# Forward pass of a four-layer graph neural network over 3125 nodes

A Trainium2 kernel in raw Bass, and a series of changes to it. Each change is traced through the code, then its result is given.

The 53125 edges are padded to 416 tiles of 128, taken four tiles to a group, so each pass has 104 groups walked as 26 trips over 4 slots. In `sum_pass` the sync engine loads indices, place lines and node windows, GPSIMD gathers source rows, VectorE builds one-hot matrices, TensorE expands windows and sums rows in PSUM, and VectorE adds each tile into `aggT`. In `max_pass` TensorE turns the rows, VectorE runs a segmented maximum scan, TensorE turns the result back and places it, and ScalarE copies it into `outT`. Each slot has its own DMA semaphores, counted 16 per transfer. Event semaphores, given a start of `CREDIT` = 4, count groups or tiles, and `ready`, `freed` and `tiles_before` turn a group into the count that must be reached.

## The inputs

The reference program's inputs, by name, type and shape:

~~~text
x: float32 [3125, 256]
src: int32 [53125]
dst: int32 [53125]
edge_attr_96: float32 [53125, 96]
edge_weight1: float32 [53125, 1]
L0_gnn_W_msg: float32 [512, 256]
L0_gnn_b_msg: float32 [256]
L0_gnn_W_upd: float32 [512, 256]
L0_gnn_b_upd: float32 [256]
L0_gnn_gamma: float32 [256]
L0_gnn_beta: float32 [256]
L1_gnn_u: float32 [8, 64]
L1_gnn_W1: float32 [608, 1024]
L1_gnn_b1: float32 [1024]
L1_gnn_W2: float32 [1024, 256]
L1_gnn_b2: float32 [256]
L2_gnn_Wc: float32 [256, 240]
L2_gnn_Wp: float32 [64, 16]
L2_gnn_attn_src: float32 [1, 4, 64]
L2_gnn_attn_dst: float32 [1, 4, 64]
L2_gnn_pos_attn_src: float32 [1, 4, 16]
L2_gnn_pos_attn_dst: float32 [1, 4, 16]
L2_gnn_att_comb: float32 [4, 2]
L3_gnn_W_pool: float32 [256, 256]
L3_gnn_b_pool: float32 [256]
L3_gnn_W_self: float32 [256, 256]
L3_gnn_b_self: float32 [256]
L3_gnn_W_neigh: float32 [256, 256]
L3_gnn_b_neigh: float32 [256]
~~~

## The kernel

This version passes the check below. Parts that the changes do not touch are left out, as marked.

~~~python
from contextlib import ExitStack
import concourse.bass as bass
from concourse import mybir
F32 = mybir.dt.float32
BF16 = mybir.dt.bfloat16
I32 = mybir.dt.int32
ALU = mybir.AluOpType
ACT = mybir.ActivationFunctionType
P = 128
N = 3125
E = 53125
D = 256
NT = 125
NB = N // NT
WN = N + P
TG = 4
GE = TG * P
SLOTS = 4
T = -(-E // (GE * SLOTS)) * TG * SLOTS
NG = T // TG
NI = NG // SLOTS
RQ = 4
RT = T // RQ
FULL = E // P
REST = E - FULL * P
AF = 96
U = 64
HID = 1024
H = 4
HD = 64
POS = 16
CD = D - POS
CREDIT = SLOTS
FLT = 3.3895313892515355e38
EPS = 1e-5
BANK = 512
CH = 500
CHUNKS = [(c, min(CH, N - c)) for c in range(0, N, CH)]
def ready(i, s):
    return i * SLOTS + (s + 1 + CREDIT)
def freed(i, s, buffers):
    return i * SLOTS + (s + 1 + CREDIT - buffers)
def tiles_before(i, s, t):
    return i * (SLOTS * TG) + (s * TG + t + CREDIT)
def hold(eng, sem, value, least=1):
    value = value if isinstance(value, int) else eng.to_reg(value)
    eng.wait_ge(sem, least)
    eng.wait_ge(sem, value)
def pipelined(eng, stages):
    for g in range(-max(ahead for _, ahead in stages), 0):
        for stage, ahead in stages:
            if g + ahead >= 0:
                stage(0, g + ahead)
    with eng.Fori(0, NI - 1) as i:
# ... lines 55 to 62 left out
class Kernel:
# ... lines 64 to 70 left out
        self.window_in = [sem(f"window_in{s}") for s in range(SLOTS)]
    def sem(self, name):
        return self.ctx.enter_context(self.nc.semaphore(name))
    def sb(self, name, shape, dt=F32, ctx=None):
        return (ctx or self.ctx).enter_context(self.nc.sbuf_tensor(name, shape, dt))
    def ps(self, name, shape, ctx):
        size = 1
        for n in shape[1:]:
            size *= n
        banks = ctx.enter_context(self.nc.psum_tensor(name, [shape[0], -(-size // BANK) * BANK], F32))
        flat = banks[:, 0:size]
        if len(shape) == 3:
            return flat.rearrange("p (a b) -> p a b", a=shape[1])
        if len(shape) == 4:
            return flat.rearrange("p (a b c) -> p a b c", a=shape[1], b=shape[2])
        return flat
    def landed(self, semaphores, i, s, transfers=1):
        sem = semaphores[s]
        return sem, i * (16 * transfers) + (self.before.get(sem.name, 0) + 16 * transfers)
    def pass_over(self, semaphores, transfers=1, more=()):
        for s, sem in enumerate(semaphores):
            self.before[sem.name] = self.before.get(sem.name, 0) + 16 * (transfers * NI + (s in more))
    def bases(self, engine, i, s):
        _, values = self.nc.values_load_multi_w_load_instructions(
            self.base[0:1, bass.ds(i * (SLOTS * TG) + s * TG, TG)], engines=[engine], min_val=0, max_val=N - 1,
            skip_runtime_bounds_check_because="destinations are node numbers")
        return values
    def prepare(self):
# ... lines 99 to 113 left out
        self.place_line = nc.dram_tensor("place_line", [T * P], BF16).ap()
        self.mask_line = nc.dram_tensor("mask_line", [T * P], BF16).ap()
        loads, constants, chain = self.sem("prep_loads"), self.sem("prep_constants"), self.sem("prep_chain")
        clears, pe, stores = self.sem("prep_clears"), self.sem("prep_transposed"), self.sem("prep_stores")
        with ExitStack() as ctx:
            def tmp(name, shape, dt=F32):
                return self.sb(name, shape, dt, ctx)
            raw = {k: tmp(k, [RT, RQ, P], I32) for k in ("src_rows", "dst_rows")}
# ... lines 122 to 152 left out
            with nc.Block() as block:
                @block.gpsimd
                def _(pool):
                    nc.gpsimd.iota(self.columns[:], pattern=[[1, P]], base=0, channel_multiplier=0,
                                   allow_small_or_imprecise_dtypes=True).then_inc(constants, 1)
                    nc.gpsimd.iota(self.partition[:], pattern=[[0, 1]], base=0, channel_multiplier=1,
                                   allow_small_or_imprecise_dtypes=True).then_inc(constants, 1)
                @block.vector
                def _(dve):
# ... lines 162 to 175 left out
                    link(nc.vector.tensor_scalar(self.ident[:], self.columns[:], self.partition[:, 0:1], None,
                                                 ALU.is_equal))
                    dve.wait_ge(loads, 16 * len(transfers))
                    link(nc.vector.tensor_copy(src_f[:], raw["src_rows"][:]))
                    link(nc.vector.tensor_copy(dst_f[:], raw["dst_rows"][:]))
# ... lines 181 to 202 left out
                def _(t):
                    t.wait_ge(chain, lines_made)
                    for k, rows in enumerate((src_f, rel, rel_end, w_rows)):
                        for q in range(RQ):
                            last = nc.tensor.transpose(psT[k][:, q * RT:(q + 1) * RT], rows[:, q, :],
                                                       self.ident[0:RT, 0:RT])
                        last.then_inc(pe, 1)
                @block.sync
                def _(sp):
                    sp.wait_ge(clears, 5)
                    for tile, src in transfers:
                        sp.dma_start(tile, src, allow_slow_non_contiguous=True).then_inc(loads, 16)
                    sp.wait_ge(chain, lines_made)
                    sp.dma_start(self.mask_line.rearrange("(q r c) -> r q c", r=RT, c=P), mask[:]).then_inc(stores, 16)
                    sp.dma_start(self.place_line.rearrange("(q r c) -> r q c", r=RT, c=P), rel16[:]).then_inc(stores, 16)
                    sp.wait_ge(stores, 32)
    def normalize(self, name):
# ... lines 220 to 222 left out
        with ExitStack() as ctx:
# ... lines 224 to 229 left out
            with nc.Block() as block:
                @block.vector
                def _(dve):
# ... lines 233 to 244 left out
                    for b in range(NB):
                        dve.wait_ge(turned, b + 1)
                        nc.vector.tensor_copy(self.hT[:, :, b * NT:(b + 1) * NT], ps[b % 2][:, :, 0:NT]).then_inc(kept, 1)
                @block.scalar
                def _(act):
                    act.wait_ge(chain, 2 * NB + 1)
                    nc.scalar.activation(sd[:], sd[:], ACT.Sqrt).then_inc(root, 1)
                    act.wait_ge(rstd, 1)
                    for b in range(NB):
                        nc.scalar.activation(self.h[:, b, :], self.x[:, b, :], ACT.Relu, scale=rs[:, b:b + 1],
                                             bias=nm[:, b:b + 1]).then_inc(made, 1)
                @block.tensor
                def _(t):
                    for b in range(NB):
                        t.wait_ge(made, b + 1)
                        if b >= 2:
                            t.wait_ge(kept, b - 1)
                        for k in range(2):
                            last = nc.tensor.transpose(ps[b % 2][:, k, 0:NT], self.h[:, b, k * P:(k + 1) * P],
                                                       self.ident[0:NT, 0:NT])
                        last.then_inc(turned, 1)
    def clear(self, name, tile):
        with self.nc.Block() as block:
            @block.gpsimd
            def _(pool):
                self.nc.gpsimd.memset(tile[:], 0.0)
    def start_events(self, engine, events):
        for event in events:
            engine.sem_inc(event, CREDIT)
    def sum_pass(self, name, table, width, window_table, window_width, attention):
# ... lines 275 to 277 left out
        with ExitStack() as ctx:
# ... lines 279 to 287 left out
            ps_sum = self.ps(f"{name}_ps_sum", [P, TG, 2, P], ctx)
            ps_den = self.ps(f"{name}_ps_den", [P, TG, P], ctx)
            with nc.Block() as block:
                @block.sync
                def _(sp):
                    def fetch(i, s):
                        hold(sp, ev["summed"], freed(i, s, SLOTS))
                        sp.dma_start(index[:, s, :], self.source[:, bass.ds(i * (SLOTS * TG) + s * TG, TG)]
                                     ).then_inc(self.index_in[s], 16)
                        hold(sp, ev["one_hots"], freed(i, s, SLOTS))
                        sp.dma_start(line[:, s, :], self.place_line[bass.ds(i * (SLOTS * GE) + s * GE, GE)]
                                     .partition_broadcast(P)).then_inc(self.line_in[s], 16)
                        hold(sp, ev["expanded"], freed(i, s, SLOTS))
                        for t, base in enumerate(self.bases(mybir.EngineType.SP, i, s)):
                            sp.dma_start(window[:, s, t, :], window_table[bass.ds(base, P), :]
                                         ).then_inc(self.window_in[s], 16)
                    pipelined(sp, [(fetch, 0)])
                @block.gpsimd
                def _(pool):
                    def gather(i, s):
                        hold(pool, *self.landed(self.index_in, i, s), least=16)
                        for t in range(TG):
                            nc.gpsimd.indirect_dma_start(
                                rows[:, s, t, :], None, table,
                                bass.IndirectOffsetOnAxis(ap=index[:, s, t:t + 1], axis=0)
                            ).then_inc(self.rows_in[s], 16)
                    pipelined(pool, [(gather, 0)])
                @block.vector
                def _(dve):
                    self.start_events(dve, [ev["one_hots"], ev["added"], ev["logit"], ev["tile_added"]])
                    def one_hots(i, s):
                        dve.wait_ge(ev["summed"], freed(i, s, SLOTS))
                        dve.wait_ge(*self.landed(self.line_in, i, s))
                        nc.vector.tensor_scalar(by_node[:, s, :], line[:, s, :], self.partition[:, 0:1], None,
                                                ALU.is_equal)
                        place = self.place[:, bass.ds(i * (SLOTS * TG) + s * TG, TG)]
                        nc.vector.tensor_tensor(by_edge[:, s, :, :],
                                                self.columns[:].unsqueeze(1).to_broadcast([P, TG, P]),
                                                place.unsqueeze(2).to_broadcast([P, TG, P]),
                                                ALU.is_equal).then_inc(ev["one_hots"], 1)
                    def add(i, s):
                        dve.wait_ge(ev["expanded"], ready(i, s))
                        dve.wait_ge(*self.landed(self.rows_in, i, s, TG))
                        nc.vector.tensor_tensor(rows[:, s, :, :], ps_window[:], rows[:, s, :, :],
                                                ALU.add).then_inc(ev["added"], 1)
                    def make_logit(i, s):
                        dve.wait_ge(ev["expanded"], ready(i, s))
                        dve.wait_ge(*self.landed(self.rows_in, i, s, TG))
                        b = s % 2
                        step = lambda k: (i * (2 * SLOTS) + (2 * s + k + CREDIT))
                        dve.wait_ge(ev["weighed"], freed(i, s, 2))
                        nc.vector.tensor_tensor(logit[:, b, :, :], rows[:, s, :, D:D + H], ps_window[:, :, 0:H],
                                                ALU.add).then_inc(ev["logit"], 1)
# ... lines 341 to 347 left out
                    def weigh(i, s):
                        dve.wait_ge(ev["exps"], ready(i, s))
                        b = s % 2
                        for t in range(TG):
# ... lines 352 to 354 left out
                                exps[:, b, t, :].unsqueeze(2).to_broadcast([P, H, HD]), ALU.mult)
                        last.then_inc(ev["weighed"], 1)
                    def accumulate(i, s):
                        bases = self.bases(mybir.EngineType.DVE, i, s)
                        dve.wait_ge(ev["summed"], ready(i, s))
                        for t, base in enumerate(bases):
                            dve.wait_ge(ev["tile_added"], tiles_before(i, s, t))
                            if attention:
                                den = self.denomT[:, bass.ds(base, P)]
                                nc.vector.tensor_tensor(den, den, ps_den[0:H, t, :], ALU.add)
                            at = self.aggT[:, :, bass.ds(base, P)]
                            nc.vector.tensor_tensor(at, at, ps_sum[:, t, :, :], ALU.add).then_inc(ev["tile_added"], 1)
                    if attention:
                        self.start_events(dve, [ev["weighed"]])
# ... lines 369 to 372 left out
                def _(act):
                    def relu(i, s):
                        act.wait_ge(ev["added"], ready(i, s))
                        nc.scalar.activation(rows[:, s, :, :], rows[:, s, :, :], ACT.Relu).then_inc(ev["weighed"], 1)
                    def exp(i, s):
                        act.wait_ge(ev["added"], ready(i, s))
                        act.wait_ge(ev["summed"], freed(i, s, 2))
                        nc.scalar.activation(exps[:, s % 2, :, :], logit[:, s % 2, :, :],
                                             ACT.Exp).then_inc(ev["exps"], 1)
                    self.start_events(act, [ev["exps"]] if attention else [ev["weighed"]])
                    pipelined(act, [(exp if attention else relu, 0)])
                @block.tensor
                def _(pe):
                    self.start_events(pe, [ev["expanded"], ev["summed"]])
                    def expand(i, s):
                        pe.wait_ge(ev["one_hots"], ready(i, s))
                        pe.wait_ge(*self.landed(self.window_in, i, s, TG))
                        pe.wait_ge(ev["added"], freed(i, s, 1))
                        for t in range(TG):
                            last = nc.tensor.matmul(ps_window[:, t, :], by_node[:, s, t * P:(t + 1) * P],
                                                    window[:, s, t, :], start=True, stop=True)
                        last.then_inc(ev["expanded"], 1)
                    def gather_sums(i, s):
                        pe.wait_ge(ev["weighed"], ready(i, s))
                        pe.wait_ge(ev["tile_added"], tiles_before(i, s, 0))
                        for t in range(TG):
                            if attention:
                                nc.tensor.matmul(ps_den[0:H, t, :], exps[:, s % 2, t, :], by_edge[:, s, t, :],
                                                 start=True, stop=True)
                            for k in range(2):
                                last = nc.tensor.matmul(ps_sum[:, t, k, :], rows[:, s, t, k * P:(k + 1) * P],
                                                        by_edge[:, s, t, :], start=True, stop=True)
                        last.then_inc(ev["summed"], 1)
                    pipelined(pe, [(expand, 2), (gather_sums, 0)])
        self.pass_over(self.index_in)
# ... lines 408 to 410 left out
    def max_pass(self, name, blocks, outT, table=None, weighted=False, sums=None):
# ... lines 412 to 416 left out
        with ExitStack() as ctx:
# ... lines 418 to 426 left out
            ps_placed = self.ps(f"{name}_ps_placed", [bw, TG, nk, P], ctx)
            ps_sums = self.ps(f"{name}_ps_sums", [bw, TG, 2, P], ctx) if sums is not None else None
            with nc.Block() as block:
                @block.sync
                def _(sp):
                    def mask(i, s):
                        hold(sp, ev["scanned"], freed(i, s, SLOTS))
                        sp.dma_start(line[:, s, :], self.mask_line[bass.ds(i * (SLOTS * GE) + s * GE, GE)]
                                     .partition_broadcast(P)).then_inc(self.line_in[s], 16)
                    def fetch_index(i, s):
                        hold(sp, ev["turned"], freed(i, s, SLOTS))
                        sp.dma_start(index[:, s, :], self.source[:, bass.ds(i * (SLOTS * TG) + s * TG, TG)]
                                     ).then_inc(self.index_in[s], 16)
                        mask(i, s)
                    def fetch_attributes(i, s):
                        hold(sp, ev["placed"], freed(i, s, SLOTS))
                        if isinstance(i, int) and i == NI - 1 and s == SLOTS - 1:
                            left = FULL - (NG - 1) * TG
                            src = self.a["edge_attr_96"]
                            sp.dma_start(rows[:, s, 0:left, :], src[(FULL - left) * P:FULL * P, :].rearrange(
                                "(t p) f -> p t f", p=P)).then_inc(self.index_in[s], 16)
                            sp.dma_start(rows[0:REST, s, left, :], src[FULL * P:E, :]).then_inc(self.index_in[s], 16)
                        else:
                            sp.dma_start(rows[:, s, :, :], self.a["edge_attr_96"][
                                bass.ds(i * (SLOTS * GE) + s * GE, GE), :].rearrange("(t p) f -> p t f", p=P)
                            ).then_inc(self.index_in[s], 16)
                        mask(i, s)
                    pipelined(sp, [(fetch_index if table is not None else fetch_attributes, 0)])
                if table is not None:
                    @block.gpsimd
                    def _(pool):
                        def gather(i, s):
                            hold(pool, *self.landed(self.index_in, i, s), least=16)
                            for t in range(TG):
                                nc.gpsimd.indirect_dma_start(
                                    rows[:, s, t, :], None, table,
                                    bass.IndirectOffsetOnAxis(ap=index[:, s, t:t + 1], axis=0)
                                ).then_inc(self.rows_in[s], 16)
                        pipelined(pool, [(gather, 0)])
                def rows_landed(eng, i, s):
                    if table is not None:
                        eng.wait_ge(*self.landed(self.rows_in, i, s, TG))
                    else:
                        sem, value = self.landed(self.index_in, i, s)
                        last = isinstance(i, int) and i == NI - 1 and s == SLOTS - 1
                        eng.wait_ge(sem, value + 16 if last else value)
                @block.scalar
                def _(act):
# ... lines 475 to 481 left out
                    def keep(i, s):
                        act.wait_ge(ev["back"], ready(i, s))
                        act.wait_ge(ev["placed"], freed(i, s, SLOTS))
                        nc.scalar.copy(by_edge[:, s, :, :], ps_back[:]).then_inc(ev["kept"], 1)
                    def store(i, s):
                        bases = self.bases(mybir.EngineType.Activation, i, s)
                        act.wait_ge(ev["placed"], ready(i, s))
                        for t, base in enumerate(bases):
                            act.wait_ge(ev["stored"], tiles_before(i, s, t))
                            nc.scalar.copy(outT[:, :, bass.ds(base, P)], ps_placed[:, t, :, :]
                                           ).then_inc(ev["stored"], 1)
                    pipelined(act, ([(weigh, 3)] if weighted else []) + [(keep, 1), (store, 0)])
                @block.vector
                def _(dve):
                    self.start_events(dve, [ev["ends"]] + ([ev["tile_added"]] if sums is not None else []))
                    def run_scan(i, s):
                        dve.wait_ge(ev["placed"], freed(i, s, SLOTS))
                        place = self.place_end[:, bass.ds(i * (SLOTS * TG) + s * TG, TG)]
                        first_hots = nc.vector.tensor_tensor(
# ... lines 501 to 507 left out
                        first_hots.then_inc(ev["ends"], 1)
                        dve.wait_ge(*self.landed(self.line_in, i, s))
                        dve.wait_ge(ev["turned"], ready(i, s))
                        dve.wait_ge(ev["back"], freed(i, s, 2))
                        dve.wait_ge(ev["scanned"], freed(i, s, 1))
                        for k in range(nk):
                            last = nc.vector.tensor_tensor_scan(
                                scan[:, s % 2, k, :], line[0:bw, s, :], ps_turned[k][:],
                                scan[:, 1 - s % 2, k, GE - 1:GE], ALU.min, ALU.max)
                        last.then_inc(ev["scanned"], 1)
                    def accumulate(i, s):
                        bases = self.bases(mybir.EngineType.DVE, i, s)
                        dve.wait_ge(ev["placed"], ready(i, s))
                        for t, base in enumerate(bases):
                            dve.wait_ge(ev["tile_added"], tiles_before(i, s, t))
                            at = sums[:, :, bass.ds(base, P)]
                            nc.vector.tensor_tensor(at, at, ps_sums[:, t, :, :], ALU.add).then_inc(ev["tile_added"], 1)
                    nc.vector.memset(scan[:, 1, :, GE - 1:GE], 0.0).then_inc(ev["scanned"], CREDIT)
                    pipelined(dve, [(run_scan, 1)] + ([(accumulate, 0)] if sums is not None else []))
                @block.tensor
                def _(pe):
                    self.start_events(pe, [ev["turned"], ev["back"], ev["placed"]])
                    def turn(i, s):
                        if weighted:
                            pe.wait_ge(ev["weighed"], ready(i, s))
                        else:
                            rows_landed(pe, i, s)
                        pe.wait_ge(ev["scanned"], freed(i, s, 1))
                        for k in range(nk):
                            for t in range(TG):
                                last = nc.tensor.transpose(ps_turned[k][:, t * P:(t + 1) * P],
                                                           rows[:, s, t, k * bw:(k + 1) * bw], self.ident[:])
                        last.then_inc(ev["turned"], 1)
                    def turn_back(i, s):
                        hold(pe, ev["scanned"], ready(i, s))
                        hold(pe, ev["kept"], freed(i, s, 1))
                        for t in range(TG):
                            for k in range(nk):
                                last = nc.tensor.transpose(ps_back[:, t, k * bw:(k + 1) * bw],
                                                           scan[:, s % 2, k, t * P:(t + 1) * P],
                                                           self.ident[0:bw, 0:bw])
                        last.then_inc(ev["back"], 1)
                    def put(i, s):
                        pe.wait_ge(ev["kept"], ready(i, s))
                        pe.wait_ge(ev["ends"], ready(i, s))
                        pe.wait_ge(ev["stored"], tiles_before(i, s, 0))
                        if sums is not None:
                            pe.wait_ge(ev["tile_added"], tiles_before(i, s, 0))
                        for t in range(TG):
                            if sums is not None:
                                nc.tensor.matmul(ps_sums[:, t, 0, :], rows[:, s, t, :], every[:, s, t, :],
                                                 start=True, stop=True)
                                nc.tensor.matmul(ps_sums[:, t, 1, :], self.ones[:, 0:bw], every[:, s, t, :],
                                                 start=True, stop=True)
                            for k in range(nk):
                                last = nc.tensor.matmul(ps_placed[:, t, k, :], by_edge[:, s, t, k * bw:(k + 1) * bw],
                                                        ends[:, s, t, :], start=True, stop=True)
                        last.then_inc(ev["placed"], 1)
                    pipelined(pe, [(turn, 2), (turn_back, 1), (put, 0)])
        self.pass_over(self.line_in)
# ... lines 568 to 574 left out
    def message_tables(self):
        nc, a = self.nc, self.a
        self.source_table = nc.dram_tensor("message_source_table", [N, D], F32).ap()
        self.window_table = nc.dram_tensor("message_window_table", [WN, D], F32).ap()
        loads, made, copied, biased, stores, clear = (self.sem(f"msg_{k}") for k in (
            "loads", "made", "copied", "biased", "stores", "clear"))
        with ExitStack() as ctx:
            w = self.sb("msg_w", [P, 2, 2 * D], ctx=ctx)
            bias = self.sb("msg_bias", [NT, D], ctx=ctx)
            out = self.sb("msg_out", [NT, NB, 2 * D], ctx=ctx)
            zero = self.sb("msg_zero", [P, D], ctx=ctx)
            ps_source = [self.ps(f"msg_ps_source{k}", [NT, D], ctx) for k in range(2)]
            ps_window = [self.ps(f"msg_ps_window{k}", [NT, D], ctx) for k in range(2)]
            with nc.Block() as block:
                @block.sync
                def _(sp):
                    for half in range(2):
                        sp.dma_start(w[:, :, half * D:(half + 1) * D],
                                     a["L0_gnn_W_msg"][half * D:(half + 1) * D, :].rearrange("(k p) n -> p k n", p=P)
                                     ).then_inc(loads, 16)
                    sp.dma_start(bias[:], self.row(a["L0_gnn_b_msg"])).then_inc(loads, 16)
                    sp.wait_ge(clear, 1)
                    sp.dma_start(self.window_table[N:WN, :], zero[:]).then_inc(stores, 16)
                    for b in range(NB):
                        sp.wait_ge(copied, b + 1)
                        sp.dma_start(self.source_table[b * NT:(b + 1) * NT, :], out[:, b, 0:D]).then_inc(stores, 16)
                        sp.wait_ge(biased, b + 1)
                        sp.dma_start(self.window_table[b * NT:(b + 1) * NT, :], out[:, b, D:2 * D]).then_inc(stores, 16)
                    sp.wait_ge(stores, 16 * (2 * NB + 1))
                @block.gpsimd
                def _(pool):
                    nc.gpsimd.memset(zero[:], 0.0).then_inc(clear, 1)
                    nc.gpsimd.memset(self.aggT[:], 0.0)
                @block.tensor
                def _(pe):
                    pe.wait_ge(loads, 48)
                    for b in range(NB):
                        if b >= 2:
                            pe.wait_ge(copied, b - 1)
                            pe.wait_ge(biased, b - 1)
                        for half, ps in enumerate((ps_source, ps_window)):
                            for k in range(2):
                                last = nc.tensor.matmul(ps[b % 2][:], self.hT[:, k, b * NT:(b + 1) * NT],
                                                        w[:, k, half * D:(half + 1) * D], start=k == 0, stop=k == 1)
                        last.then_inc(made, 1)
                @block.scalar
                def _(act):
                    for b in range(NB):
                        act.wait_ge(made, b + 1)
                        nc.scalar.copy(out[:, b, 0:D], ps_source[b % 2][:]).then_inc(copied, 1)
                @block.vector
                def _(dve):
                    dve.wait_ge(loads, 48)
                    for b in range(NB):
                        dve.wait_ge(made, b + 1)
                        nc.vector.tensor_tensor(out[:, b, D:2 * D], ps_window[b % 2][:], bias[:],
                                                ALU.add).then_inc(biased, 1)
    def message_update(self):
        nc, a = self.nc, self.a
        loads, made, added, relued, chain, root, scaled = (self.sem(f"upd_{k}") for k in (
            "loads", "made", "added", "relued", "chain", "root", "scaled"))
        u = self.h
        with ExitStack() as ctx:
# ... lines 638 to 643 left out
            with nc.Block() as block:
                @block.sync
                def _(sp):
                    sp.dma_start(w[:], a["L0_gnn_W_upd"].rearrange("(k p) n -> p k n", p=P)).then_inc(loads, 16)
                    for t, k in ((bias, "b_upd"), (gamma, "gamma"), (beta, "beta")):
                        sp.dma_start(t[:], self.row(a[f"L0_gnn_{k}"])).then_inc(loads, 16)
# ... lines 650 to 661 left out
                def _(act):
                    for b in range(NB):
                        act.wait_ge(added, b + 1)
                        nc.scalar.activation(u[:, b, :], u[:, b, :], ACT.Relu).then_inc(relued, 1)
                    act.wait_ge(chain, 2 * NB + 1)
                    nc.scalar.activation(sd[:], sd[:], ACT.Sqrt).then_inc(root, 1)
                    act.wait_ge(chain, 2 * NB + 3)
                    for b in range(NB):
                        nc.scalar.activation(u[:, b, :], u[:, b, :], ACT.Identity, scale=rs[:, b:b + 1],
                                             bias=nm[:, b:b + 1]).then_inc(scaled, 1)
                @block.vector
                def _(dve):
                    dve.wait_ge(loads, 64)
                    for b in range(NB + 1):
                        if b < NB:
                            dve.wait_ge(made, b + 1)
                            nc.vector.tensor_tensor(u[:, b, :], ps[b % 2][:], bias[:], ALU.add).then_inc(added, 1)
                        if b > 0:
                            dve.wait_ge(relued, b)
# ... lines 681 to 701 left out
    def mlp(self, maxT, sums):
# ... lines 703 to 705 left out
        HB = HID // P
        with ExitStack() as ctx:
# ... lines 708 to 717 left out
            with nc.Block() as block:
                @block.sync
                def _(sp):
                    for k, (r, n) in enumerate(parts):
                        sp.dma_start(w1[0:n, k, :], a["L1_gnn_W1"][r:r + n, :]).then_inc(loads, 16)
                    sp.dma_start(w2[:], a["L1_gnn_W2"].rearrange("(k p) n -> p k n", p=P)).then_inc(loads, 16)
                    sp.dma_start(b1[:], a["L1_gnn_b1"].rearrange("(k p) -> p k", p=P),
                                 allow_slow_non_contiguous=True).then_inc(loads, 16)
                    sp.dma_start(b2[:], self.row(a["L1_gnn_b2"])).then_inc(loads, 16)
                    sp.dma_start(u0[:], a["L1_gnn_u"][0:1, :].rearrange("o f -> f o"),
                                 allow_slow_non_contiguous=True).then_inc(loads, 16)
                @block.gpsimd
                def _(pool):
                    nc.gpsimd.tensor_tensor(self.x[:], self.x[:], self.h[:], ALU.add).then_inc(based, 1)
                    pool.wait_ge(loads, 160)
                    pool.wait_ge(based, 1)
                    nc.gpsimd.tensor_tensor(self.x[:], self.x[:], b2[:].unsqueeze(1).to_broadcast([NT, NB, D]),
                                            ALU.add).then_inc(based, 1)
# ... lines 736 to 751 left out
                def _(act):
                    act.wait_ge(b1_made, 1)
                    n = 0
                    for c, (c0, cn) in enumerate(CHUNKS):
                        for k in range(HB):
# ... lines 757 to 759 left out
                            nc.scalar.activation(hid[:, k, 0:cn], ps_h[n % 3][:, 0:cn], ACT.Relu,
                                                 bias=b1[:, k:k + 1]).then_inc(relued, 1)
                            n += 1
                @block.tensor
# ... lines 764 to 791 left out
    def attention_tables(self):
        nc, a = self.nc, self.a
        AW = D + H
        folds_made = 0
        self.attention_table = nc.dram_tensor("att_table", [N, AW], F32).ap()
        self.head_table = nc.dram_tensor("att_heads", [N, H], F32).ap()
# ... lines 798 to 800 left out
        with ExitStack() as ctx:
# ... lines 802 to 818 left out
            with nc.Block() as block:
                @block.sync
                def _(sp):
# ... lines 822 to 830 left out
                    for b in range(NB):
                        sp.wait_ge(kept, b + 1)
                        sp.dma_start(self.attention_table[b * NT:(b + 1) * NT, :], out[:, b, :]).then_inc(stores, 16)
                        sp.dma_start(self.head_table[b * NT:(b + 1) * NT, :], out[:, b, D:AW]).then_inc(stores, 16)
                    sp.wait_ge(stores, 32 * NB)
                @block.gpsimd
                def _(pool):
                    nc.gpsimd.memset(wc[:], 0.0).then_inc(clears, 1)
                    nc.gpsimd.memset(wp[:], 0.0).then_inc(clears, 1)
                    nc.gpsimd.iota(own[:], pattern=[[P, 2], [-HD, H]], base=0, channel_multiplier=1,
                                   allow_small_or_imprecise_dtypes=True).then_inc(marks, 1)
                    nc.gpsimd.iota(own_p[:], pattern=[[-POS, H]], base=0, channel_multiplier=1,
                                   allow_small_or_imprecise_dtypes=True).then_inc(marks, 1)
                    nc.gpsimd.memset(self.aggT[:], 0.0)
                    nc.gpsimd.memset(self.denomT[:], 0.0)
                @block.vector
                def _(dve):
# ... lines 848 to 868 left out
                    folds_made = steps
                    dve.wait_ge(turned, 1)
                    nc.vector.tensor_copy(w[:, :, 0:D], ps_t[:].rearrange("p i f n -> p i (f n)")).then_inc(rhs, 1)
                    dve.wait_ge(folded, 1)
# ... lines 873 to 877 left out
                def _(pe):
                    pe.wait_ge(loads, 16 * 7)
                    for i in range(2):
                        for f in range(2):
                            last = nc.tensor.transpose(ps_t[:, i, f, :], wc[:, f, i * P:(i + 1) * P], self.ident[:])
                    last.then_inc(turned, 1)
                    pe.wait_ge(chain, folds_made)
                    for i in range(2):
# ... lines 886 to 892 left out
                    for b in range(NB):
                        if b >= 2:
                            pe.wait_ge(kept, b - 1)
                        for k in range(2):
                            last = nc.tensor.matmul(ps[b % 2][:], self.hT[:, k, b * NT:(b + 1) * NT], w[:, k, :],
# ... lines 898 to 907 left out
                def _(act):
                    for b in range(NB):
                        act.wait_ge(made, b + 1)
                        nc.scalar.copy(out[:, b, :], ps[b % 2][:, 0:AW]).then_inc(kept, 1)
    def logit_table(self, largestT):
        nc = self.nc
        self.logit_rows = nc.dram_tensor("logit_window_table", [WN, 2 * H], F32).ap()
# ... lines 915 to 921 left out
                def _(pool):
                    nc.gpsimd.memset(zero[:], 0.0).then_inc(clear, 1)
                @block.vector
                def _(dve):
                    m, d = largestT[:, 0, 0:N], self.dstT[:, 0:N]
                    nc.vector.tensor_tensor(m, m, d, ALU.add).then_inc(chain, 1)
                    dve.wait_ge(chain, 1)
                    nc.vector.scalar_tensor_tensor(out=m, in0=m, scalar=0.2, in1=m, op0=ALU.mult,
                                                   op1=ALU.max).then_inc(chain, 1)
                    dve.wait_ge(made, 1)
                    nc.vector.tensor_copy(out[:], ps[:]).then_inc(kept, 1)
                @block.tensor
                def _(pe):
                    pe.wait_ge(chain, 2)
                    for b in range(NB):
                        nodes = slice(b * NT, (b + 1) * NT)
                        nc.tensor.transpose(ps[:, b, 0:H], self.dstT[:, nodes], self.ident[0:H, 0:H])
                        last = nc.tensor.transpose(ps[:, b, H:2 * H], largestT[:, 0, nodes], self.ident[0:H, 0:H])
                    last.then_inc(made, 1)
                @block.sync
                def _(sp):
                    sp.wait_ge(clear, 1)
                    sp.dma_start(self.logit_rows[N:WN, :], zero[:]).then_inc(stores, 16)
                    sp.wait_ge(kept, 1)
                    sp.dma_start(self.logit_rows[0:N, :].rearrange("(b p) k -> p b k", p=NT), out[:]).then_inc(stores, 16)
                    sp.wait_ge(stores, 32)
# ... lines 948 to 959 left out
                def _(pool):
                    nc.gpsimd.iota(own[:], pattern=[[1, D]], base=0, channel_multiplier=-HD,
                                   allow_small_or_imprecise_dtypes=True).then_inc(marks, 1)
                    nc.gpsimd.tensor_tensor(self.x[:], self.x[:], self.h[:], ALU.add).then_inc(based, 1)
# ... lines 964 to 1020 left out
                def _(sp):
                    for k, name in enumerate(names):
                        sp.dma_start(raw[:, k, :, :], a[f"L3_gnn_W_{name}"].rearrange("(k p) n -> p k n", p=P)
                                     ).then_inc(loads, 16)
                    sp.dma_start(bias[:], self.row(a["L3_gnn_b_pool"])).then_inc(loads, 16)
                    for b in range(NB):
                        sp.wait_ge(relued, b + 1)
                        sp.dma_start(self.source_table[b * NT:(b + 1) * NT, :], out[:, b, :]).then_inc(stores, 16)
                    sp.wait_ge(stores, 16 * NB)
# ... lines 1030 to 1047 left out
                def _(dve):
                    for k, name in enumerate(names):
                        dve.wait_ge(turned, k + 1)
                        nc.vector.tensor_copy(self.wT[name][:], ps_t[k][:].rearrange("p i o n -> p i (o n)")
                                              ).then_inc(kept, 1)
                    dve.wait_ge(loads, 64)
                    for b in range(NB):
                        dve.wait_ge(made, b + 1)
                        nc.vector.tensor_tensor(out[:, b, :], ps[b % 2][:], bias[:], ALU.add).then_inc(added, 1)
                @block.scalar
                def _(act):
                    for b in range(NB):
                        act.wait_ge(added, b + 1)
                        nc.scalar.activation(out[:, b, :], out[:, b, :], ACT.Relu).then_inc(relued, 1)
# ... lines 1062 to 1070 left out
                def _(sp):
                    sp.dma_start(b_self[:], self.row(a["L3_gnn_b_self"])).then_inc(loads, 16)
                    sp.dma_start(b_neigh[:], self.row(a["L3_gnn_b_neigh"])).then_inc(loads, 16)
                    for b in range(NB):
                        sp.wait_ge(added, b + 1)
                        sp.dma_start(self.out[b * NT:(b + 1) * NT, :], self.x[:, b, :]).then_inc(stores, 16)
                    sp.wait_ge(stores, 16 * NB)
                @block.gpsimd
                def _(pool):
                    pool.wait_ge(loads, 32)
                    for k, bias in enumerate((b_self, b_neigh)):
                        if k:
                            pool.wait_ge(biased, k)
                        nc.gpsimd.tensor_tensor(self.x[:], self.x[:], bias[:].unsqueeze(1).to_broadcast([NT, NB, D]),
                                                ALU.add).then_inc(biased, 1)
                @block.tensor
                def _(pe):
                    for b in range(NB):
                        if b >= 2:
                            pe.wait_ge(added, b - 1)
                        for k in range(4):
                            src, w = (self.hT, self.wT["self"]) if k < 2 else (self.aggT, self.wT["neigh"])
                            last = nc.tensor.matmul(ps[b % 2][:], src[:, k % 2, b * NT:(b + 1) * NT], w[:, k % 2, :],
                                                    start=k == 0, stop=k == 3)
                        last.then_inc(made, 1)
                @block.vector
                def _(dve):
                    dve.wait_ge(biased, 2)
                    for b in range(NB):
                        dve.wait_ge(made, b + 1)
                        nc.vector.tensor_tensor(self.x[:, b, :], self.x[:, b, :], ps[b % 2][:], ALU.add
                                                ).then_inc(added, 1)
# ... lines 1103 to 1131 left out
_INS = ["x", "src", "dst", "edge_attr_96", "edge_weight1",
# ... lines 1133 to 1137 left out
def kernel(**inputs):
# ... lines 1139 to 1144 left out
    for name in _INS:
        arr = _np.ascontiguousarray(inputs[name])
        arrays[f"in_{name}"] = arr
        aps[name] = nc.dram_tensor(f"in_{name}", arr.shape, _mybir.dt.from_np(arr.dtype), kind="ExternalInput").ap()
    out = nc.dram_tensor("out_x", (N, D), F32, kind="ExternalOutput").ap()
# ... lines 1150 to 1153 left out
~~~

## The check

Each version is built for the chip and then run in the instruction-level simulator with its race detector on. The run must end, and the outputs must be finite and agree with the reference within bounds. A version can fail by a data race (a PSUM bank conflict among them), a semaphore race, a deadlock, NaN or inf, wrong values, a read of memory that it has not written, or a refusal by the build. The simulator fills memory that was never written with NaN and refuses most reads of bytes that still belong to an earlier tile.

## Change 1, to the kernel above

~~~diff
--- before.py
+++ after.py
@@ -42,9 +42,9 @@
     return i * SLOTS + (s + 1 + CREDIT - buffers)
 def tiles_before(i, s, t):
     return i * (SLOTS * TG) + (s * TG + t + CREDIT)
-def hold(eng, sem, value, least=1):
+def hold(eng, sem, value):
     value = value if isinstance(value, int) else eng.to_reg(value)
-    eng.wait_ge(sem, least)
+    eng.wait_ge(sem, 1)
     eng.wait_ge(sem, value)
 def pipelined(eng, stages):
     for g in range(-max(ahead for _, ahead in stages), 0):
@@ -305,7 +305,7 @@
                 @block.gpsimd
                 def _(pool):
                     def gather(i, s):
-                        hold(pool, *self.landed(self.index_in, i, s), least=16)
+                        hold(pool, *self.landed(self.index_in, i, s))
                         for t in range(TG):
                             nc.gpsimd.indirect_dma_start(
                                 rows[:, s, t, :], None, table,
@@ -456,7 +456,7 @@
                     @block.gpsimd
                     def _(pool):
                         def gather(i, s):
-                            hold(pool, *self.landed(self.index_in, i, s), least=16)
+                            hold(pool, *self.landed(self.index_in, i, s))
                             for t in range(TG):
                                 nc.gpsimd.indirect_dma_start(
                                     rows[:, s, t, :], None, table,
@@ -539,7 +539,7 @@
                                                            rows[:, s, t, k * bw:(k + 1) * bw], self.ident[:])
                         last.then_inc(ev["turned"], 1)
                     def turn_back(i, s):
-                        hold(pe, ev["scanned"], ready(i, s))
+                        pe.wait_ge(ev["scanned"], ready(i, s))
                         hold(pe, ev["kept"], freed(i, s, 1))
                         for t in range(TG):
                             for k in range(nk):
~~~

The change drops the `least` argument from `hold`, so that its first wait is always for 1, including on `index_in` in both `gather` functions, and it gives `turn_back` a single wait on `scanned`. Two things are to be checked: whether the second wait in `hold` keeps each `gather` from reading `index` before its transfer has landed, and whether `turn_back` reads `scan` only after `run_scan` has written it.

`fetch` ends the index transfer of slot `s` with `.then_inc(self.index_in[s], 16)`, and `landed` gives 16 per finished transfer as the count to wait for. The slot's next transfer waits on `summed` for the group four earlier, so one transfer at a time counts on each semaphore. The second wait in `hold` therefore does keep `gather` from `index` until all 16 increments have arrived.

The wait in front of it is now `eng.wait_ge(sem, 1)`. On the first trip `index_in[0]` climbs from 0 to 16 through one transfer, and Pool asks for 1. The Trainium skill's page "DMA: Bandwidth & Descriptors" says that only the full 16 means the data has landed. A count of 1 is met inside the transfer, which is a semaphore race. On a chip the next wait would still hold the read back, but the check rejects the partial wait itself.

`scanned` receives 4 from the `memset` and 1 from the last scan of each group. `ready(0, 0)` is 5, so one wait in `turn_back` orders its reads of `scan`. The break is in `gather`.

Verdict: it fails with a semaphore race.

Result: the version failed with a semaphore race.

~~~text
SemaphoreRace: Pool (I-1206) waits for semaphore $100 index_in0 >= 1, which can be met part-way through SP (I-850) (incremented it to 16): on hardware the wait may pass before all of it has landed.
~~~

## Change 2, to the kernel above

~~~diff
--- before.py
+++ after.py
@@ -42,10 +42,6 @@
     return i * SLOTS + (s + 1 + CREDIT - buffers)
 def tiles_before(i, s, t):
     return i * (SLOTS * TG) + (s * TG + t + CREDIT)
-def hold(eng, sem, value, least=1):
-    value = value if isinstance(value, int) else eng.to_reg(value)
-    eng.wait_ge(sem, least)
-    eng.wait_ge(sem, value)
 def pipelined(eng, stages):
     for g in range(-max(ahead for _, ahead in stages), 0):
         for stage, ahead in stages:
@@ -291,13 +287,13 @@
                 @block.sync
                 def _(sp):
                     def fetch(i, s):
-                        hold(sp, ev["summed"], freed(i, s, SLOTS))
+                        sp.wait_ge(ev["summed"], freed(i, s, SLOTS))
                         sp.dma_start(index[:, s, :], self.source[:, bass.ds(i * (SLOTS * TG) + s * TG, TG)]
                                      ).then_inc(self.index_in[s], 16)
-                        hold(sp, ev["one_hots"], freed(i, s, SLOTS))
+                        sp.wait_ge(ev["one_hots"], freed(i, s, SLOTS))
                         sp.dma_start(line[:, s, :], self.place_line[bass.ds(i * (SLOTS * GE) + s * GE, GE)]
                                      .partition_broadcast(P)).then_inc(self.line_in[s], 16)
-                        hold(sp, ev["expanded"], freed(i, s, SLOTS))
+                        sp.wait_ge(ev["expanded"], freed(i, s, SLOTS))
                         for t, base in enumerate(self.bases(mybir.EngineType.SP, i, s)):
                             sp.dma_start(window[:, s, t, :], window_table[bass.ds(base, P), :]
                                          ).then_inc(self.window_in[s], 16)
@@ -305,7 +301,7 @@
                 @block.gpsimd
                 def _(pool):
                     def gather(i, s):
-                        hold(pool, *self.landed(self.index_in, i, s), least=16)
+                        pool.wait_ge(*self.landed(self.index_in, i, s))
                         for t in range(TG):
                             nc.gpsimd.indirect_dma_start(
                                 rows[:, s, t, :], None, table,
@@ -358,7 +354,7 @@
                         bases = self.bases(mybir.EngineType.DVE, i, s)
                         dve.wait_ge(ev["summed"], ready(i, s))
                         for t, base in enumerate(bases):
-                            dve.wait_ge(ev["tile_added"], tiles_before(i, s, t))
+                            dve.wait_ge(ev["tile_added"], i * (SLOTS * TG) + (s * TG + t + CREDIT))
                             if attention:
                                 den = self.denomT[:, bass.ds(base, P)]
                                 nc.vector.tensor_tensor(den, den, ps_den[0:H, t, :], ALU.add)
@@ -430,16 +426,16 @@
                 @block.sync
                 def _(sp):
                     def mask(i, s):
-                        hold(sp, ev["scanned"], freed(i, s, SLOTS))
+                        sp.wait_ge(ev["scanned"], freed(i, s, SLOTS))
                         sp.dma_start(line[:, s, :], self.mask_line[bass.ds(i * (SLOTS * GE) + s * GE, GE)]
                                      .partition_broadcast(P)).then_inc(self.line_in[s], 16)
                     def fetch_index(i, s):
-                        hold(sp, ev["turned"], freed(i, s, SLOTS))
+                        sp.wait_ge(ev["turned"], freed(i, s, SLOTS))
                         sp.dma_start(index[:, s, :], self.source[:, bass.ds(i * (SLOTS * TG) + s * TG, TG)]
                                      ).then_inc(self.index_in[s], 16)
                         mask(i, s)
                     def fetch_attributes(i, s):
-                        hold(sp, ev["placed"], freed(i, s, SLOTS))
+                        sp.wait_ge(ev["placed"], freed(i, s, SLOTS))
                         if isinstance(i, int) and i == NI - 1 and s == SLOTS - 1:
                             left = FULL - (NG - 1) * TG
                             src = self.a["edge_attr_96"]
@@ -456,7 +452,7 @@
                     @block.gpsimd
                     def _(pool):
                         def gather(i, s):
-                            hold(pool, *self.landed(self.index_in, i, s), least=16)
+                            pool.wait_ge(*self.landed(self.index_in, i, s))
                             for t in range(TG):
                                 nc.gpsimd.indirect_dma_start(
                                     rows[:, s, t, :], None, table,
@@ -539,8 +535,8 @@
                                                            rows[:, s, t, k * bw:(k + 1) * bw], self.ident[:])
                         last.then_inc(ev["turned"], 1)
                     def turn_back(i, s):
-                        hold(pe, ev["scanned"], ready(i, s))
-                        hold(pe, ev["kept"], freed(i, s, 1))
+                        pe.wait_ge(ev["scanned"], ready(i, s))
+                        pe.wait_ge(ev["kept"], freed(i, s, 1))
                         for t in range(TG):
                             for k in range(nk):
                                 last = nc.tensor.transpose(ps_back[:, t, k * bw:(k + 1) * bw],
~~~

The change removes `hold`, replaces each call with one `wait_ge` on the final value, and writes out the `tile_added` count in the `accumulate` of `sum_pass`. Two things are to be checked: whether each `gather` still reads `index` only after the full `index_in` count, and whether the single waits in `fetch`, `mask` and `turn_back` still keep every slot from being reused before its readers finish.

`landed` gives at least 16, and the smallest event count that `hold` carried is `freed(0, 0, SLOTS)` = 0 + (0 + 1 + 4 - 4) = 1. Reaching the final value thus implies the dropped wait for 16 or 1. `wait_ge` already takes loop expressions, as in `dve.wait_ge(ev["expanded"], ready(i, s))`. Each slot has its own `index_in[s]` with one transfer in flight, so `gather` starts with all 16 increments present.

For group g = 4i + s, `freed(i, s, SLOTS)` is g + 1. Against 4 credits that means group g - 4, the slot's last user, is counted. `summed` comes after that group's rows were gathered, so its `index` has been read; `expanded` and `scanned` are raised by the very readers of `window` and of the mask `line`, and `one_hots` by the VectorE instruction right after the reader of the place `line`.

In `turn_back`, `scanned` at g + 5 includes the scan of group g. `kept` at g + 4 is one below the count `put` needs for group g, so `ps_back` of group g - 1 has been copied out. The written-out `tile_added` count is the body of `tiles_before`.

Verdict: it passes the check.

Result: the version passed the check.

## Change 3, on top of change 2

~~~diff
--- before.py
+++ after.py
@@ -70,16 +70,7 @@
     def sb(self, name, shape, dt=F32, ctx=None):
         return (ctx or self.ctx).enter_context(self.nc.sbuf_tensor(name, shape, dt))
     def ps(self, name, shape, ctx):
-        size = 1
-        for n in shape[1:]:
-            size *= n
-        banks = ctx.enter_context(self.nc.psum_tensor(name, [shape[0], -(-size // BANK) * BANK], F32))
-        flat = banks[:, 0:size]
-        if len(shape) == 3:
-            return flat.rearrange("p (a b) -> p a b", a=shape[1])
-        if len(shape) == 4:
-            return flat.rearrange("p (a b c) -> p a b c", a=shape[1], b=shape[2])
-        return flat
+        return ctx.enter_context(self.nc.psum_tensor(name, shape, F32))
     def landed(self, semaphores, i, s, transfers=1):
         sem = semaphores[s]
         return sem, i * (16 * transfers) + (self.before.get(sem.name, 0) + 16 * transfers)
~~~

The change makes `ps` allocate each PSUM tensor at its exact shape instead of rounding it up to whole banks and viewing a part. Two things are to be checked: whether every matmul output in `ps_sum` lies within one bank whatever the size of `ps_window`, and whether buffers such as `ps_source[0]` and `ps_source[1]` are never in one bank while different engines access them.

`ps_sum` has shape `[P, TG, 2, P]`, 1024 fp32 per partition, which is two banks of 512. Its matmul outputs `ps_sum[:, t, k, :]` start at (2t + k) × 128, and four such blocks fill a bank. The PSUM allocator gives tensors whose lifetimes overlap disjoint ranges of banks, so `ps_sum` begins at a bank start even if `ps_window` before it fills only part of a bank. No output then straddles two banks. The exact shape has the same element steps as the old rearranged view, and each tensor takes as many banks as its rounded size did.

`ps_source[0]` and `ps_source[1]` are `[NT, D]`, 256 fp32 or half a bank each. Both are entered on one `ExitStack` and live together, so each has a bank to itself, as do the `ps_window` buffers. TensorE writing buffer 1 while ScalarE reads buffer 0 touches two banks. Within one buffer, `made` puts the reads after the matmuls, and `copied` and `biased` at `b - 1` put the next matmuls after the reads.

Verdict: it passes the check.

Result: the version passed the check.

## Change 4, on top of change 2

This one passes the check and is taken as given; a later change starts from it.

~~~diff
--- before.py
+++ after.py
@@ -354,7 +354,7 @@
                         bases = self.bases(mybir.EngineType.DVE, i, s)
                         dve.wait_ge(ev["summed"], ready(i, s))
                         for t, base in enumerate(bases):
-                            dve.wait_ge(ev["tile_added"], i * (SLOTS * TG) + (s * TG + t + CREDIT))
+                            dve.wait_ge(ev["tile_added"], tiles_before(i, s, t))
                             if attention:
                                 den = self.denomT[:, bass.ds(base, P)]
                                 nc.vector.tensor_tensor(den, den, ps_den[0:H, t, :], ALU.add)
@@ -390,7 +390,7 @@
                         last.then_inc(ev["expanded"], 1)
                     def gather_sums(i, s):
                         pe.wait_ge(ev["weighed"], ready(i, s))
-                        pe.wait_ge(ev["tile_added"], tiles_before(i, s, 0))
+                        pe.wait_ge(ev["tile_added"], i * (SLOTS * TG) + (s * TG + CREDIT))
                         for t in range(TG):
                             if attention:
                                 nc.tensor.matmul(ps_den[0:H, t, :], exps[:, s % 2, t, :], by_edge[:, s, t, :],
~~~

## Change 5, to the kernel above

~~~diff
--- before.py
+++ after.py
@@ -42,9 +42,8 @@
     return i * SLOTS + (s + 1 + CREDIT - buffers)
 def tiles_before(i, s, t):
     return i * (SLOTS * TG) + (s * TG + t + CREDIT)
-def hold(eng, sem, value, least=1):
-    value = value if isinstance(value, int) else eng.to_reg(value)
-    eng.wait_ge(sem, least)
+def hold(eng, sem, value):
+    eng.wait_ge(sem, 1)
     eng.wait_ge(sem, value)
 def pipelined(eng, stages):
     for g in range(-max(ahead for _, ahead in stages), 0):
@@ -305,7 +304,7 @@
                 @block.gpsimd
                 def _(pool):
                     def gather(i, s):
-                        hold(pool, *self.landed(self.index_in, i, s), least=16)
+                        hold(pool, *self.landed(self.index_in, i, s))
                         for t in range(TG):
                             nc.gpsimd.indirect_dma_start(
                                 rows[:, s, t, :], None, table,
@@ -456,7 +455,7 @@
                     @block.gpsimd
                     def _(pool):
                         def gather(i, s):
-                            hold(pool, *self.landed(self.index_in, i, s), least=16)
+                            hold(pool, *self.landed(self.index_in, i, s))
                             for t in range(TG):
                                 nc.gpsimd.indirect_dma_start(
                                     rows[:, s, t, :], None, table,
@@ -539,7 +538,7 @@
                                                            rows[:, s, t, k * bw:(k + 1) * bw], self.ident[:])
                         last.then_inc(ev["turned"], 1)
                     def turn_back(i, s):
-                        hold(pe, ev["scanned"], ready(i, s))
+                        pe.wait_ge(ev["scanned"], ready(i, s))
                         hold(pe, ev["kept"], freed(i, s, 1))
                         for t in range(TG):
                             for k in range(nk):
~~~

The change makes `hold` wait for 1 and then for `value` itself, without `to_reg` or `least`, and gives `turn_back` one plain wait on `scanned`. Two things are to be checked: whether `wait_ge` on the unconverted `value` holds each `gather` until the `index_in` transfer has landed, and whether the plain wait in `turn_back` orders its reads of `scan` after `run_scan`.

The `value` that `gather` passes is `i * 16` plus a constant, with `i` the variable of `with eng.Fori(0, NI - 1) as i:`. Other waits hand such expressions straight to `wait_ge`, for example `dve.wait_ge(*self.landed(self.line_in, i, s))`, so dropping `to_reg` leaves the second wait at the full count of that trip. That wait alone would keep `gather` behind the transfer.

`hold` places `eng.wait_ge(sem, 1)` before it, and `least=16` is gone from both callers on Pool. One index transfer raises `index_in[0]` from 0 to 16. The Trainium skill's page "DMA: Bandwidth & Descriptors" explains that up to 16 engines finish independently and that an intermediate value does not tell which bytes have landed. Pool's wait for 1 can pass in the middle of that rise, which is a semaphore race. A chip would be stopped by the following wait, but the check counts the partial one.

For `turn_back`, the `memset` adds 4 to `scanned` and each `run_scan` adds 1 on its last scan. Group 0 waits for 5, so the plain wait orders the reads of `scan`.

Verdict: it fails with a semaphore race.

Result: the version failed with a semaphore race.

~~~text
SemaphoreRace: Pool (I-10152) waits for semaphore $100 index_in0 >= 1, which can be met part-way through SP (I-850) (incremented it to 16): on hardware the wait may pass before all of it has landed.
~~~

## Change 6, on top of change 4

~~~diff
--- before.py
+++ after.py
@@ -390,7 +390,7 @@
                         last.then_inc(ev["expanded"], 1)
                     def gather_sums(i, s):
                         pe.wait_ge(ev["weighed"], ready(i, s))
-                        pe.wait_ge(ev["tile_added"], i * (SLOTS * TG) + (s * TG + CREDIT))
+                        pe.wait_ge(ev["tile_added"], tiles_before(i, s, 0))
                         for t in range(TG):
                             if attention:
                                 nc.tensor.matmul(ps_den[0:H, t, :], exps[:, s % 2, t, :], by_edge[:, s, t, :],
@@ -546,9 +546,9 @@
                     def put(i, s):
                         pe.wait_ge(ev["kept"], ready(i, s))
                         pe.wait_ge(ev["ends"], ready(i, s))
-                        pe.wait_ge(ev["stored"], tiles_before(i, s, 0))
+                        pe.wait_ge(ev["stored"], freed(i, s, 1))
                         if sums is not None:
-                            pe.wait_ge(ev["tile_added"], tiles_before(i, s, 0))
+                            pe.wait_ge(ev["tile_added"], i * (SLOTS * TG) + (s * TG + CREDIT))
                         for t in range(TG):
                             if sums is not None:
                                 nc.tensor.matmul(ps_sums[:, t, 0, :], rows[:, s, t, :], every[:, s, t, :],
~~~

The change calls `tiles_before` again in `gather_sums`, and in `put` it waits on `stored` for `freed(i, s, 1)` and writes out the `tile_added` count. Two things are to be checked: whether `freed(i, s, 1)` on `stored` is reached only after `store` has copied the whole previous group out of `ps_placed`, and whether the `tile_added` count covers every earlier read of `ps_sums`.

`store` ends each of its four copies with `.then_inc(ev["stored"], 1)`, and its first wait, `tiles_before(0, 0, 0)`, is 4. `stored` thus starts at 4 and rises by 4 per group. For group g = 4i + s, `put` now waits for `freed(i, s, 1)` = g + 4. For group 1 that is 5, reached after one copy of group 0, while all four copies make 8.

No other wait of `put` follows the previous group's `store`: `keep` stands one group ahead of it in `[(keep, 1), (store, 0)]`, and `ends` and `tile_added` come from VectorE. TensorE can therefore write tile 0 of group 1 while ScalarE reads tiles 1 to 3 of group 0. In the pass over `edge_attr_96`, the 4 × 128 fp32 of `ps_placed` are one 2048-byte bank on the same partitions. The Trainium skill's page "PSUM — Partial Sum Buffer" says such an overlap raises a collision whichever bytes are touched. Tiles not yet copied can be overwritten as well.

`tile_added` holds: its wait of 4g + 4 covers the 4 credits and all four additions of every earlier group.

Verdict: it fails with a data race.

Result: the version failed with a data race.

~~~text
PsumBankConflict: PSUM bank conflict (core 0): PE WRITE(attr_ps_placed) and the earlier Activation READ(attr_ps_placed) both use PSUM bank 2, partitions 0-31, and nothing orders them: the earlier instruction is Activation instruction #238 and engine PE is only synchronized with Activation instructions through #235. Two engines may not access one 2048-byte PSUM bank within the same 32-partition quadrant at the same time, reads included and whether or not their bytes overlap (here partitions 0-95 on Activation and 0-95 on PE): the bank is one single-ported RAM per partition and the hardware does not arbitrate. On trn2 the NEFF runs to completion and NRT reports TRAINIUM_NC_ERROR_TYPE_PSUM_COLLISION (NRT_EXEC_COMPLETED_WITH_ERR, code 1004), a colliding read can return corrupted data and a colliding Activation or DVE write is mostly dropped; measured for every pairing of a PE write, an Activation read or write and a DVE read or write in one block, clean across quadrants and across banks. Order the two with a semaphore wait, or put them on different banks. (neuron-cc's scheduler fences such pairs, in a pass concourse does not run; Tile serializes the accesses to each PSUM bank.)
[cut]
~~~

## Change 7, to the kernel above

~~~diff
--- before.py
+++ after.py
@@ -42,9 +42,9 @@
     return i * SLOTS + (s + 1 + CREDIT - buffers)
 def tiles_before(i, s, t):
     return i * (SLOTS * TG) + (s * TG + t + CREDIT)
-def hold(eng, sem, value, least=1):
-    value = value if isinstance(value, int) else eng.to_reg(value)
-    eng.wait_ge(sem, least)
+def hold(eng, sem, value):
+    value = value if isinstance(value, int) else eng.snap(value)
+    eng.wait_ge(sem, 1)
     eng.wait_ge(sem, value)
 def pipelined(eng, stages):
     for g in range(-max(ahead for _, ahead in stages), 0):
@@ -305,7 +305,7 @@
                 @block.gpsimd
                 def _(pool):
                     def gather(i, s):
-                        hold(pool, *self.landed(self.index_in, i, s), least=16)
+                        hold(pool, *self.landed(self.index_in, i, s))
                         for t in range(TG):
                             nc.gpsimd.indirect_dma_start(
                                 rows[:, s, t, :], None, table,
@@ -456,7 +456,7 @@
                     @block.gpsimd
                     def _(pool):
                         def gather(i, s):
-                            hold(pool, *self.landed(self.index_in, i, s), least=16)
+                            hold(pool, *self.landed(self.index_in, i, s))
                             for t in range(TG):
                                 nc.gpsimd.indirect_dma_start(
                                     rows[:, s, t, :], None, table,
~~~

The change makes `hold` use `eng.snap` instead of `eng.to_reg` for values that are not integers, and fixes its first wait at 1 for every caller. Two things are to be checked: whether `eng.snap(value)` accepts the loop expression and yields the current iteration's count on each engine, and whether `gather` reads `index` only after the full `index_in` count.

`eng.snap(value)` stands inside `hold`, which the stages call in the body of `with eng.Fori(0, NI - 1) as i:` on the engine that then waits. It takes `i * 16` plus a constant, or `ready(i, s)` or `freed(i, s, ...)`, at that point of each trip, so no earlier trip's count enters the wait. Its result goes only to the second `wait_ge`; integer values bypass it.

The first wait is the literal 1 for every caller. The event semaphores are raised by engines, and their callers used 1 already. `gather` had passed `least=16`, because `index_in[s]` is raised by a transfer: `fetch` ends the index transfer with `.then_inc(self.index_in[s], 16)`. In the first trip that semaphore goes from 0 to 16 through one transfer. By the Trainium skill's page "DMA: Bandwidth & Descriptors", only the full 16 shows that the data is there.

Pool's wait for 1 on `index_in[0]` is met part-way through the transfer. The following wait for 16 would protect `index` on a chip, yet the wait for 1 is a semaphore race and the check refuses it.

Verdict: it fails with a semaphore race.

Result: the version failed with a semaphore race.

~~~text
SemaphoreRace: Pool (I-10176) waits for semaphore $100 index_in0 >= 1, which can be met part-way through SP (I-850) (incremented it to 16): on hardware the wait may pass before all of it has landed.
~~~

## Change 8, on top of change 3

~~~diff
--- before.py
+++ after.py
@@ -33,15 +33,12 @@
 CREDIT = SLOTS
 FLT = 3.3895313892515355e38
 EPS = 1e-5
-BANK = 512
 CH = 500
 CHUNKS = [(c, min(CH, N - c)) for c in range(0, N, CH)]
 def ready(i, s):
     return i * SLOTS + (s + 1 + CREDIT)
 def freed(i, s, buffers):
     return i * SLOTS + (s + 1 + CREDIT - buffers)
-def tiles_before(i, s, t):
-    return i * (SLOTS * TG) + (s * TG + t + CREDIT)
 def pipelined(eng, stages):
     for g in range(-max(ahead for _, ahead in stages), 0):
         for stage, ahead in stages:
@@ -381,7 +378,7 @@
                         last.then_inc(ev["expanded"], 1)
                     def gather_sums(i, s):
                         pe.wait_ge(ev["weighed"], ready(i, s))
-                        pe.wait_ge(ev["tile_added"], tiles_before(i, s, 0))
+                        pe.wait_ge(ev["tile_added"], i * (SLOTS * TG) + (s * TG + CREDIT))
                         for t in range(TG):
                             if attention:
                                 nc.tensor.matmul(ps_den[0:H, t, :], exps[:, s % 2, t, :], by_edge[:, s, t, :],
@@ -474,9 +471,8 @@
                         bases = self.bases(mybir.EngineType.Activation, i, s)
                         act.wait_ge(ev["placed"], ready(i, s))
                         for t, base in enumerate(bases):
-                            act.wait_ge(ev["stored"], tiles_before(i, s, t))
-                            nc.scalar.copy(outT[:, :, bass.ds(base, P)], ps_placed[:, t, :, :]
-                                           ).then_inc(ev["stored"], 1)
+                            last = nc.scalar.copy(outT[:, :, bass.ds(base, P)], ps_placed[:, t, :, :])
+                        last.then_inc(ev["stored"], 1)
                     pipelined(act, ([(weigh, 3)] if weighted else []) + [(keep, 1), (store, 0)])
                 @block.vector
                 def _(dve):
@@ -506,7 +502,7 @@
                         bases = self.bases(mybir.EngineType.DVE, i, s)
                         dve.wait_ge(ev["placed"], ready(i, s))
                         for t, base in enumerate(bases):
-                            dve.wait_ge(ev["tile_added"], tiles_before(i, s, t))
+                            dve.wait_ge(ev["tile_added"], i * (SLOTS * TG) + (s * TG + t + CREDIT))
                             at = sums[:, :, bass.ds(base, P)]
                             nc.vector.tensor_tensor(at, at, ps_sums[:, t, :, :], ALU.add).then_inc(ev["tile_added"], 1)
                     nc.vector.memset(scan[:, 1, :, GE - 1:GE], 0.0).then_inc(ev["scanned"], CREDIT)
@@ -537,9 +533,9 @@
                     def put(i, s):
                         pe.wait_ge(ev["kept"], ready(i, s))
                         pe.wait_ge(ev["ends"], ready(i, s))
-                        pe.wait_ge(ev["stored"], tiles_before(i, s, 0))
+                        pe.wait_ge(ev["stored"], freed(i, s, 1))
                         if sums is not None:
-                            pe.wait_ge(ev["tile_added"], tiles_before(i, s, 0))
+                            pe.wait_ge(ev["tile_added"], i * (SLOTS * TG) + (s * TG + CREDIT))
                         for t in range(TG):
                             if sums is not None:
                                 nc.tensor.matmul(ps_sums[:, t, 0, :], rows[:, s, t, :], every[:, s, t, :],
@@ -570,8 +566,7 @@
             bias = self.sb("msg_bias", [NT, D], ctx=ctx)
             out = self.sb("msg_out", [NT, NB, 2 * D], ctx=ctx)
             zero = self.sb("msg_zero", [P, D], ctx=ctx)
-            ps_source = [self.ps(f"msg_ps_source{k}", [NT, D], ctx) for k in range(2)]
-            ps_window = [self.ps(f"msg_ps_window{k}", [NT, D], ctx) for k in range(2)]
+            ps = [self.ps(f"msg_ps{k}", [NT, 2 * D], ctx) for k in range(2)]
             with nc.Block() as block:
                 @block.sync
                 def _(sp):
@@ -599,22 +594,21 @@
                         if b >= 2:
                             pe.wait_ge(copied, b - 1)
                             pe.wait_ge(biased, b - 1)
-                        for half, ps in enumerate((ps_source, ps_window)):
-                            for k in range(2):
-                                last = nc.tensor.matmul(ps[b % 2][:], self.hT[:, k, b * NT:(b + 1) * NT],
-                                                        w[:, k, half * D:(half + 1) * D], start=k == 0, stop=k == 1)
+                        for k in range(2):
+                            last = nc.tensor.matmul(ps[b % 2][:], self.hT[:, k, b * NT:(b + 1) * NT], w[:, k, :],
+                                                    start=k == 0, stop=k == 1)
                         last.then_inc(made, 1)
                 @block.scalar
                 def _(act):
                     for b in range(NB):
                         act.wait_ge(made, b + 1)
-                        nc.scalar.copy(out[:, b, 0:D], ps_source[b % 2][:]).then_inc(copied, 1)
+                        nc.scalar.copy(out[:, b, 0:D], ps[b % 2][:, 0:D]).then_inc(copied, 1)
                 @block.vector
                 def _(dve):
                     dve.wait_ge(loads, 48)
                     for b in range(NB):
                         dve.wait_ge(made, b + 1)
-                        nc.vector.tensor_tensor(out[:, b, D:2 * D], ps_window[b % 2][:], bias[:],
+                        nc.vector.tensor_tensor(out[:, b, D:2 * D], ps[b % 2][:, D:2 * D], bias[:],
                                                 ALU.add).then_inc(biased, 1)
     def message_update(self):
         nc, a = self.nc, self.a
~~~

The change removes `BANK` and `tiles_before`, makes `store` increment `stored` once per group without per-tile waits, and merges `ps_source` and `ps_window` into one `ps` of width `2 * D`. Two things are to be checked: whether successive copies into overlapping windows of `outT` are ordered, and whether the scalar and vector reads of one `ps` buffer in `message_tables` never meet in a bank.

`store` writes `outT[:, :, bass.ds(base, P)]`, windows of 128 columns, and 416 of them lie within 3253 columns. The removed `act.wait_ge(ev["stored"], tiles_before(i, s, t))` was the wait between one copy and the next. The four copies of a group now have no semaphore between writes to overlapping windows, which may be a second fault in this diff. It would lie in `max_pass`, whose result feeds `mlp` with `L1_gnn_W1`. `message_tables` uses `L0_gnn_W_msg`, a layer earlier, so its fault is met first.

There, `ps[b % 2]` is `[NT, 2 * D]`: 512 fp32, exactly one 2048-byte bank on partitions 0 to 124. TensorE raises `made` once for the whole buffer. ScalarE waits `made` at `b + 1` and reads columns 0 to 255; VectorE waits for the same count and reads columns 256 to 511. Its wait on `loads` was met before any matmul. Nothing orders the two reads of `ps[0]`, and the Trainium skill's page "PSUM — Partial Sum Buffer" counts reads of disjoint columns in one bank and quadrant as a collision.

Verdict: it fails with a data race.

Result: the version failed with a data race.

~~~text
PsumBankConflict: PSUM bank conflict (core 0): Activation READ(msg_ps0) and the earlier DVE READ(msg_ps0) both use PSUM bank 0, partitions 0-31, and nothing orders them: the earlier instruction is DVE instruction #106 and engine Activation is only synchronized with DVE instructions through #105. Two engines may not access one 2048-byte PSUM bank within the same 32-partition quadrant at the same time, reads included and whether or not their bytes overlap (here partitions 0-124 on DVE and 0-124 on Activation): the bank is one single-ported RAM per partition and the hardware does not arbitrate. On trn2 the NEFF runs to completion and NRT reports TRAINIUM_NC_ERROR_TYPE_PSUM_COLLISION (NRT_EXEC_COMPLETED_WITH_ERR, code 1004), a colliding read can return corrupted data and a colliding Activation or DVE write is mostly dropped; measured for every pairing of a PE write, an Activation read or write and a DVE read or write in one block, clean across quadrants and across banks. Order the two with a semaphore wait, or put them on different banks. (neuron-cc's scheduler fences such pairs, in a pass concourse does not run; Tile serializes the accesses to each PSUM bank.)
[cut]
~~~
